# A change to a kernel

A Trainium2 kernel in raw Bass. Each change is traced through the code before it is run; then its result is given, and at the end why.

## The inputs

From the reference program:

~~~python
kernel_name = 'mk_perceiver_d1_seqx_r4_239a18'
~~~

The reference program's inputs, by name, type and shape:

~~~text
x: float32 [16, 64, 1024]
ctx_4096: float32 [16, 1024, 1024]
L0_xattn_x1_scale: float32 [1]
L0_xattn_x1_zp: float32 [1]
L0_xattn_x2_scale: float32 [1]
L0_xattn_x2_zp: float32 [1]
L0_attn_qkv_w: float32 [1024, 3072]
L0_attn_qkv_b: float32 [3072]
L0_attn_out_w: float32 [1024, 1024]
L0_attn_out_b: float32 [1024]
L0_ffn_W: float32 [1024, 1024]
L0_ffn_bias: float32 [1024]
L0_ffn_A: float32 [16, 16, 1024]
L0_ffn_Bf: float32 [16, 1024, 16]
L0_ffn_coeffs: float32 [16]
L0_ffn_scales: float32 [16]
~~~

## The kernel

This version passes the check below. Parts that the changes do not touch are left out, as marked.

~~~python
from contextlib import ExitStack
import numpy as np
import concourse.bass as bass
from concourse import mybir
P = 128
BATCH, SEQ, DM = 16, 64, 1024
CTX = 1024
HEADS, DH = 32, 32
HALF = DH // 2
PAIRS = BATCH // 2
KC = DM // P
NT = 512
RANK = 256
CHUNKS = 2 * CTX // P
GROUPS = 4
HPG = HEADS // GROUPS
EPS = 1e-5
MASK_SEL, MASK_VAL = 51.0, -1304.0
QMAX = 255.0
QMID = 128.0
XSC, WSC, CSC = 64.0, 64.0, 16.0
CODE_BASE = 1024.0
CODE_PAIR = 9.473556003354462e+21
RAW, RING = 2, 6
NEG_RSQRT_MAGIC = 0x5F3759DF - (1 << 22) - (1 << 31)
W_QKV, W_ALL = 24, 32
STATS_LINKS = 11
F32, F16 = mybir.dt.float32, mybir.dt.float16
I32, U8T = mybir.dt.int32, mybir.dt.uint8
ALU = mybir.AluOpType
ACT = mybir.ActivationFunctionType
AX = mybir.AxisListType
C_ID, C_COS, C_SIN, C_SCAL, C_END = 0, 128, 160, 192, 196
H_ID, H_SEL, H_MASK, H_END = 0, 128, 256, 320
def build(nc, x, ctx_in, consts, consts16, scal, qkv_w, out_w, bias_rows, out_bias, ffn_wt, ffn_bias, lora_a, lora_b, lora_w, out):
# ... lines 36 to 38 left out
    x2_dram = nc.dram_tensor("x2_scratch", (PAIRS, P, DM), F32, kind="Internal").ap()
    es = ExitStack()
    with es:
        def sb(name, shape, dt):
            return es.enter_context(nc.sbuf_tensor(name, shape, dt))
        def sem(name):
            return es.enter_context(nc.semaphore(name))
# ... lines 46 to 49 left out
        xa = sb("xa", [P, DM], F32)
# ... lines 51 to 58 left out
        at = sb("at", [P, 5 * DM], F32)
# ... lines 60 to 101 left out
        w32 = wq_l[:, :, :].rearrange("p k n -> p (k n)").bitcast(F32)
        wt = w32[:, 0:8 * DM].rearrange("p (k d) -> p k d", k=KC)
        w16 = wq_h[:, :, :].rearrange("p k n -> p (k n)")
        wf_h = w16[:, 0:8 * DM].rearrange("p (k d) -> p k d", k=KC)
        wf_l = w16[:, 8 * DM:16 * DM].rearrange("p (k d) -> p k d", k=KC)
        fbias = w16[:, 16 * DM:18 * DM].bitcast(F32)
        xs = [w16[:, (18 + 2 * n) * DM:(20 + 2 * n) * DM].bitcast(F32) for n in range(2)]
        wt_early = raw[:, :, :].rearrange("p r (h n) -> p (r h) n", n=NT)
        q1v = q1t[:, :, :, :, :].rearrange("p k b h t -> p (k b h t)")
        spare_code = spare[:, :].bitcast(F16).rearrange("p (h n) -> p h n", h=2)
        la = [[code[:, 2 * j + h, :] for h in range(2)] for j in range(2)]
        lb = [[code[:, 4 + h, :] for h in range(2)], [spare_code[:, h, :] for h in range(2)]]
        lora_stage = [raw[:, 0, :], raw[:, 1, :], q1v.bitcast(F32), lnt[:, :]]
        wt_lnt = lnt[:, :].rearrange("p (u n) -> p u n", u=2)
        yn_h = [xn_h[:, :, :], q1v[:, 0:DM].rearrange("p (k t) -> p k t", k=KC)]
        yn_l = [xn_l[:, :, :], q1v[:, DM:2 * DM].rearrange("p (k t) -> p k t", k=KC)]
        yo = [xa[:, :], outb[:, :]]
        D = [es.enter_context(nc.psum_tensor(f"dense{n}", [P, NT], F32)) for n in range(2)]
        T = [es.enter_context(nc.psum_tensor(f"turn{n}", [P, NT], F32)) for n in range(2)]
        S = [es.enter_context(nc.psum_tensor(f"score{n}", [P, NT], F32)) for n in range(2)]
        XX = es.enter_context(nc.psum_tensor("cross", [P, 2 * NT], F32))
        X = [XX[:, n * NT:(n + 1) * NT] for n in range(2)]
        s_scal = sem("s_scal")
        s_cst = sem("s_cst")
        s_c16 = sem("s_c16")
        s_ones = sem("s_ones")
        s_outb = sem("s_outb")
# ... lines 129 to 156 left out
        s_cp = sem("s_cp")
# ... lines 158 to 180 left out
        s_wt = [sem(f"s_wt{n}") for n in range(5)]
# ... lines 182 to 197 left out
        bias_low_stage = rope[:, 1, :].bitcast(F16)
        def above(value):
            return not isinstance(value, int) or value > 0
        qkt_slot = [0, 2, 1, 3]
        def order(i):
            return (0, 1, 2, 3, 4, 5) if isinstance(i, int) and i == 0 else (0, 2, 1, 3, 4, 5)
        def merge_unit(u):
            return u % KC, slice(u // KC * NT, (u // KC + 1) * NT)
        def wt_unit(u):
            k, cols = merge_unit(u)
            if u < 4:
                return wt_early[:, u, :]
            return wt_lnt[:, u - 4, :] if u < 6 else wt[:, k, cols]
        wt_load = {0: 0, 4: 1, 6: 2, 8: 3, 12: 4}
        def lora_parts(n):
            return la[n] if n < 2 else lb[n - 2]
        def staged(j):
            if j < KC:
                return v_stage[j]
            if j < 2 * KC:
                return o_stage[j - KC]
            if j < W_QKV:
                return value_stage[j - 2 * KC]
            return o_stage[j - W_QKV + 1] if j < W_ALL - 1 else spare_stage
        def chunk0_stage(c):
            return o_stage[c] if c < KC else k_stage[c - KC]
        def chunk1_stage(c):
            if 3 <= c < 7:
                return o_stage[c + 1]
            return slots[c if c < 3 else (c - 7) % 3].rearrange("p (a n) -> p a n", a=2)
        def weight_parts(j):
            kc, col = j % KC, j // KC
            both = wq[:, :, kc, col * DM:(col + 1) * DM] if col < 3 else wo[:, :, kc, :]
            return [both[:, n, :].rearrange("p (a n) -> p a n", a=2) for n in range(2)]
        @block.scalar
        def _(act):
# ... lines 234 to 236 left out
            def bias_high():
                act.wait_ge(s_brow, 48)
                act.activation(bias_t[:, :, :].rearrange("p a n -> p (a n)"), bias_stage, ACT.Copy, scale=WSC).then_inc(s_bhi, 1)
            def weight_hi(j):
                act.wait_ge(s_w[j], 16)
                if 2 * KC <= j < W_QKV:
                    act.wait_ge(s_wlo, j - 2 * KC + 1)
                elif j > W_QKV:
                    act.wait_ge(s_out, 2)
                    act.wait_ge(s_wlo, j)
                act.activation(weight_parts(j)[0], staged(j), ACT.Copy, scale=WSC).then_inc(s_whi, 1)
# ... lines 248 to 266 left out
            def x_high(i, e):
                act.wait_ge(s_xt, 2 * i + e + 1)
                act.activation(xn_h[:, 4 * e:4 * e + 4, :].rearrange("p k t -> p (k t)"), T[e][:, :],
                               ACT.Copy).then_inc(s_xh, 1)
            def a_high(i, e):
                act.wait_ge(s_at, 2 * i + e + 1)
                act.activation(q1t[:, 4 * e:4 * e + 4, :, 0, :],
                               T[e][:, :].rearrange("p (k b t) -> p k b t", k=4, b=2), ACT.Copy).then_inc(s_ah, 1)
            def qk_evac(i, j):
                act.wait_ge(s_qkt, 4 * i + j + 1)
                if j == 0 and not (isinstance(i, int) and i in (0, PAIRS - 1)):
                    act.wait_ge(s_xs, i + 2)
                act.activation(qkt[:, qkt_slot[order(i)[j]], :], T[j % 2][:, :], ACT.Copy).then_inc(s_qke, 1)
            def v_evac(i, n):
                act.wait_ge(s_qkv, 6 * i + 5 + n)
                act.activation(vv[:, n * NT:(n + 1) * NT], D[n][:, :], ACT.Copy, scale=1.0 / (XSC * WSC)).then_inc(s_v, 1)
            def exponent(i, g):
                act.wait_ge(s_sub, 4 * i + g + 1)
                act.activation(pr[:, g % 2, :], pr[:, g % 2, :], ACT.Exp).then_inc(s_exp, 1)
            def p_evac(i, g):
                act.wait_ge(s_pt, 4 * i + g + 1)
                if above(2 * i + g // 2):
                    act.wait_ge(s_pv, 2 * i + g // 2)
                act.activation(pt[:, g % 2, :], T[g % 2][:, :], ACT.Copy).then_inc(s_pte, 1)
            def c_high(i, half):
                act.wait_ge(s_pv, 2 * i + half + 1)
                ms, cols = slice(4 * half, 4 * half + 4), slice(half * NT // 2, (half + 1) * NT // 2)
                for b in range(2):
                    act.activation(c_h[:, ms, b * SEQ:(b + 1) * SEQ], S[b][:, cols].rearrange("p (m t) -> p m t", t=SEQ),
                                   ACT.Copy, scale=CSC).then_inc(s_ch, 1)
            def c_whole(half):
                act.wait_ge(s_pv, half + 1)
                ms, cols = slice(4 * half, 4 * half + 4), slice(half * NT // 2, (half + 1) * NT // 2)
                for b in range(2):
                    act.activation(c_full[:, ms, b * SEQ:(b + 1) * SEQ], S[b][:, cols].rearrange("p (m t) -> p m t", t=SEQ),
                                   ACT.Copy, scale=CSC * WSC).then_inc(s_cl, 1)
            def lora_high(n):
                act.wait_ge(s_lora[n], 16)
                if n == 0:
                    act.wait_ge(s_cmm, CHUNKS * PAIRS)
                if n == 2:
                    act.wait_ge(s_lws, 1)
                act.activation(lora_parts(n)[0], lora_stage[n], ACT.Copy,
                               scale=WSC if n < 2 else lw[:, n - 2, 0:1]).then_inc(s_lhi, 1)
            def merged_high(u):
                k, cols = merge_unit(u)
                if u == 0:
                    act.wait_ge(s_qkv, 6 * PAIRS)
                act.wait_ge(s_wsum, u + 1)
                act.activation(wf_h[:, k, cols], wt_unit(u), ACT.Copy, scale=WSC).then_inc(s_wfh, 1)
            def first_pair():
                def w(*js):
                    for j in js:
                        weight_hi(j)
                def q(*cs):
                    for c in cs:
                        quantise(1, c)
# ... lines 324 to 356 left out
            def next_pair(i, more, late=False):
                def q(*cs):
                    for c in cs:
                        quantise(i + 1, c)
                def w(j):
                    if late:
                        weight_hi(j)
                w(25)
                q(2, 3, 4)
                a_high(i + 1, 0)
                a_high(i + 1, 1)
                w(26)
                q(5, 6)
                w(27)
                qk_evac(i, 0)
                q(7, 8)
                w(28)
                qk_evac(i, 1)
                q(9)
                w(29)
                q(10, 11)
                w(30)
                exponent(i, 0)
                q(12)
                exponent(i, 1)
                q(13)
                qk_evac(i, 2)
                p_evac(i, 0)
                p_evac(i, 1)
                qk_evac(i, 3)
                q(14)
                w(31)
                v_evac(i, 0)
                q(15)
                exponent(i, 2)
                exponent(i, 3)
                c_high(i, 0)
                p_evac(i, 2)
                v_evac(i, 1)
                p_evac(i, 3)
                if more:
                    quantise(i + 2, 0)
                    quantise(i + 2, 1)
                c_high(i, 1)
                x_high(i + 1, 0)
                x_high(i + 1, 1)
            def last_pair(i):
# ... lines 404 to 409 left out
                qk_evac(i, 2)
                p_evac(i, 0)
                p_evac(i, 1)
                qk_evac(i, 3)
                v_evac(i, 0)
                exponent(i, 2)
                exponent(i, 3)
                c_high(i, 0)
                p_evac(i, 2)
                v_evac(i, 1)
                p_evac(i, 3)
                c_high(i, 1)
                for u in range(6):
                    merged_high(u)
            act.wait_ge(s_qc, 1)
            act.wait_ge(s_fill, 1)
            for c in range(4):
                quantise(0, c)
            a_high(0, 0)
            a_high(0, 1)
            bias_high()
            for c in range(4, CHUNKS):
                quantise(0, c)
            a_high(1, 0)
            a_high(1, 1)
# ... lines 435 to 438 left out
            first_pair()
            next_pair(1, True, True)
            with act.Fori(2, PAIRS - 2) as i:
                next_pair(i, True)
            next_pair(PAIRS - 2, False)
            last_pair(PAIRS - 1)
            def y_high(t, s):
                for e in range(2):
                    act.wait_ge(s_yt, 2 * t + e + 1)
                    act.activation(yn_h[s][:, 4 * e:4 * e + 4, :].rearrange("p k t -> p (k t)"), T[e][:, :],
                                   ACT.Copy).then_inc(s_yh, 1)
            y_high(0, 0)
            for u in range(6, 2 * KC):
                merged_high(u)
            y_high(1, 1)
            with act.Fori(1, PAIRS // 2) as j:
                for s in range(2):
                    y_high(2 * j + s, s)
        @block.sync
        def _(sp):
            def load_chunk(i, c):
                if isinstance(i, int) and i == 0:
                    sp.dma_start(chunk0_stage(c), ctx_v[0, c // KC, c % KC, :, :].rearrange("p (a n) -> p a n", a=2)).then_inc(s_ctx0[c], 16)
                    return
                n = c % 3
                if isinstance(i, int) and i == 1:
# ... lines 465 to 472 left out
                    sp.dma_start(chunk1_stage(c), ctx_v[i, c // KC, c % KC, :, :].rearrange("p (a n) -> p a n", a=2)).then_inc(s_ctx0[c], 16)
                    return
                if c == 2:
                    sp.wait_ge(s_xt, 2 * i)
# ... lines 477 to 497 left out
            def store_x2(i):
                sp.wait_ge(s_o, 2 * (i + 1))
                sp.dma_start(x2_dram[i, :, :], xb[:, :]).then_inc(s_st, 16)
# ... lines 501 to 524 left out
            def next_set(i, more):
                for c in range(2, 5):
                    load_chunk(i + 1, c)
                store_x2(i - 1)
                for c in range(5, CHUNKS):
                    load_chunk(i + 1, c)
                if more:
                    load_chunk(i + 2, 0)
                    load_chunk(i + 2, 1)
            with sp.Fori(1, PAIRS - 2) as i:
                next_set(i, True)
            next_set(PAIRS - 2, False)
            sp.wait_ge(s_u8, CHUNKS * PAIRS)
            wt_v = ffn_wt.rearrange("(k p) n -> p k n", p=P)
            def load_wt(n):
                ks = (slice(0, 4), slice(4, 6), slice(6, 8), slice(0, 4), slice(4, 8))[n]
                cols = slice(0, NT) if n < 3 else slice(NT, DM)
                sp.dma_start((wt_early, wt_lnt)[n] if n < 2 else wt[:, ks, cols], wt_v[:, ks, cols]).then_inc(s_wt[n], 16)
            for j in range(2):
                sp.dma_start(lora_stage[j], lora_a[j * P:(j + 1) * P, :]).then_inc(s_lora[j], 16)
            sp.dma_start(lw[:, :, :], lora_w.rearrange("(j p) c -> p j c", p=P)).then_inc(s_lw, 16)
            sp.wait_ge(s_cmm, CHUNKS * PAIRS)
            sp.dma_start(lora_stage[2], lora_b[0:P, :]).then_inc(s_lora[2], 16)
            sp.wait_ge(s_xt, 2 * PAIRS)
            sp.dma_start(lora_stage[3], lora_b[P:2 * P, :]).then_inc(s_lora[3], 16)
            store_x2(PAIRS - 2)
            sp.wait_ge(s_llo, 2)
            load_wt(0)
            sp.wait_ge(s_llo, 4)
            load_wt(1)
            sp.wait_ge(s_qkv, 6 * PAIRS)
            load_wt(2)
            sp.wait_ge(s_st, 32)
            for n in range(2):
                sp.dma_start(xs[n], x2_dram[n, :, :]).then_inc(s_x2[n], 16)
            load_wt(3)
            load_wt(4)
            sp.dma_start(fbias, ffn_bias.rearrange("(a n) -> a n", a=1).to_broadcast([P, DM])).then_inc(s_fb, 16)
            store_x2(PAIRS - 1)
            sp.wait_ge(s_st, 16 * PAIRS)
            def store(t, s):
                for n in range(2):
                    sp.wait_ge(s_res, 2 * t + n + 1)
                    cols = slice(n * NT, (n + 1) * NT)
                    sp.dma_start(out_pair[t, :, cols], yo[s][:, cols]).then_inc(s_end[s], 16)
            with sp.Fori(0, PAIRS // 2 - 1) as j:
                for s in range(2):
                    sp.wait_ge(s_y0, 2 * j + s + 1)
# ... lines 573 to 579 left out
        def _(pool):
            def rows_after_next(i):
                pool.wait_ge(s_sc, 4 * i + 2)
                pool.wait_ge(s_xs, i + 2)
                pool.dma_start(x_early, x_pair[i + 2, :, :]).then_inc(s_x, 16)
# ... lines 585 to 594 left out
            pool.dma_start(outb[:, :], out_bias.rearrange("(a n) -> a n", a=1).to_broadcast([P, DM])).then_inc(s_outb, 16)
            pool.wait_ge(s_cp, 1)
            pool.dma_start(xa[:, :], x_pair[1, :, :]).then_inc(s_x, 16)
            rows_after_next(0)
            with pool.Fori(1, PAIRS - 2) as i:
# ... lines 600 to 602 left out
        def _(dve):
            links = {"base": 0, "n": 0}
            def link(ins):
                links["n"] += 1
                ins.then_inc(s_dv, 1)
                dve.wait_ge(s_dv, links["base"] + links["n"])
# ... lines 609 to 631 left out
            def row_codes(i, src):
                link(dve.tensor_scalar(q8_tile, src, ab[:, 0:1], ab[:, 1:2], ALU.mult, ALU.subtract))
                if above(i):
                    dve.wait_ge(s_at, 2 * i)
                dve.tensor_scalar(d16, q8_tile, QMID, None, ALU.subtract, ALU.add, accum_out=rs1[:, :]).then_inc(s_a, 1)
                dve.wait_ge(s_a, i + 1)
                link(dve.tensor_scalar(rs1[:, :], rs1[:, :], qc[:, 3:4], qc[:, 4:5], ALU.mult, ALU.add))
            def out_base(i):
                if above(16 * i):
                    dve.wait_ge(s_st, 16 * i)
                else:
                    dve.wait_ge(s_outb, 16)
                dve.tensor_tensor(xb[:, :], xa[:, :], outb[:, :], ALU.add).then_inc(s_cp, 1)
            def x_shift(i):
                if isinstance(i, int) and i == 1:
                    dve.wait_ge(s_x, 16)
                    src = xa[:, :]
                else:
                    if above(i):
                        dve.wait_ge(s_cp, i)
                    src = lnt[:, :] if isinstance(i, int) and i == 0 else x_early
                dve.tensor_scalar(xa[:, :], src, rs1[:, :], None, ALU.add).then_inc(s_xs, 1)
                dve.wait_ge(s_xs, i + 1)
            def last_codes():
                c = CHUNKS - 1
                dve.wait_ge(s_ctx0[c], 16)
                dve.wait_ge(s_cmm, c - RING + 1)
                low_bytes = code[:, c % RING, :].bitcast(U8T).rearrange("p (a n b) -> p a n b", a=2, b=2)[:, 1, :, 0]
                dve.tensor_scalar(low_bytes, chunk0_stage(c)[:, 1, :], qc[:, 1:2], z2, ALU.mult, ALU.add).then_inc(s_u8half, 1)
            def norm2(i):
                dve.wait_ge(s_ce, 2 * i + 2)
                mean_rstd(xa[:, :], XSC)
                if isinstance(i, int) and i == 0:
                    dve.tensor_scalar(lnt[:, 0:NT], xa[:, 0:NT], mv[:, 0:1], nw[:, 0:1], ALU.subtract, ALU.mult).then_inc(s_xnhalf, 1)
                    dve.tensor_scalar(lnt[:, NT:DM], xa[:, NT:DM], mv[:, 0:1], nw[:, 0:1], ALU.subtract, ALU.mult).then_inc(s_xn, 1)
                else:
                    dve.tensor_scalar(lnt[:, :], xa[:, :], mv[:, 0:1], nw[:, 0:1], ALU.subtract, ALU.mult).then_inc(s_xn, 1)
            def x_low(i, e):
                dve.wait_ge(s_xh, 2 * i + e + 1)
                dve.tensor_tensor(xn_l[:, 4 * e:4 * e + 4, :].rearrange("p k t -> p (k t)"), T[e][:, :],
                                  xn_h[:, 4 * e:4 * e + 4, :].rearrange("p k t -> p (k t)"), ALU.subtract).then_inc(s_xl, 1)
            def weight_lo(j):
                dve.wait_ge(s_whi, j + 1)
                hi, lo = weight_parts(j)
                dve.scalar_tensor_tensor(lo, staged(j), WSC, hi, ALU.mult, ALU.subtract).then_inc(s_wlo, 1)
            def cross_evac(i, b):
                dve.wait_ge(s_cmm, CHUNKS * i + 8 * (b + 1))
                rows = slice(b * SEQ, (b + 1) * SEQ)
                link(dve.scalar_tensor_tensor(xa[rows, :], XX[0:SEQ, :], qc[0:SEQ, 2:3], xa[rows, :], ALU.mult, ALU.add))
                dve.scalar_tensor_tensor(xa[rows, :], XX[SEQ:P, :], qc[SEQ:P, 2:3], xa[rows, :], ALU.mult, ALU.add).then_inc(s_ce, 1)
            def rotate(i, j):
                dve.wait_ge(s_qkv, 6 * i + j + 1)
                if above(4 * i + j):
                    dve.wait_ge(s_qr, 4 * i + j)
                src = D[j % 2][:, :].rearrange("p (h d) -> p h d", d=DH)
                t1 = rope[:, 0, :].rearrange("p (h d) -> p h d", d=DH)
                t2 = rope[:, 1, :].rearrange("p (h d) -> p h d", d=DH)
                dve.tensor_tensor(t1, src, cosb, ALU.mult)
                dve.tensor_tensor(t2[:, :, 0:HALF], src[:, :, HALF:DH], sin_lo, ALU.mult)
                dve.tensor_tensor(t2[:, :, HALF:DH], src[:, :, 0:HALF], sin_hi, ALU.mult).then_inc(s_rt, 1)
                dve.wait_ge(s_rt, 4 * i + j + 1)
                if above(4 * i + j - 1):
                    dve.wait_ge(s_qkt, 4 * i + j - 1)
                dve.tensor_tensor(rope[:, 2 + j % 2, :], rope[:, 0, :], rope[:, 1, :], ALU.add).then_inc(s_qr, 1)
            def softmax_in(i, g):
                p3 = pr[:, g % 2, :].rearrange("p (h k) -> p h k", k=SEQ)
                s3 = S[g % 2][:, :].rearrange("p (h k) -> p h k", k=SEQ)
                dve.wait_ge(s_sc, 4 * i + g + 1)
                link(dve.tensor_reduce(smx[:, g % 2, :], s3, AX.X, ALU.max))
                if above(4 * i + g - 1):
                    dve.wait_ge(s_pt, 4 * i + g - 1)
                dve.tensor_tensor(p3, s3, smx[:, g % 2, :].unsqueeze(2).to_broadcast([P, HPG, SEQ]),
                                  ALU.subtract).then_inc(s_sub, 1)
            def softmax_out(i, g):
                p3 = pr[:, g % 2, :].rearrange("p (h k) -> p h k", k=SEQ)
                dve.wait_ge(s_exp, 4 * i + g + 1)
                link(dve.tensor_reduce(ssum[:, g % 2, :], p3, AX.X, ALU.add))
                link(dve.reciprocal(ssum[:, g % 2, :], ssum[:, g % 2, :]))
                dve.tensor_tensor(p3, p3, ssum[:, g % 2, :].unsqueeze(2).to_broadcast([P, HPG, SEQ]),
                                  ALU.mult).then_inc(s_p, 1)
            def c_low(i, half):
                ms, cols = slice(4 * half, 4 * half + 4), slice(half * NT // 2, (half + 1) * NT // 2)
                for b in range(2):
                    dve.wait_ge(s_ch, 4 * i + 2 * half + b - 3)
                    tokens = slice(b * SEQ, (b + 1) * SEQ)
                    dve.scalar_tensor_tensor(c_l[:, ms, tokens], S[b][:, cols].rearrange("p (m t) -> p m t", t=SEQ), CSC,
                                             c_h[:, ms, tokens], ALU.mult, ALU.subtract).then_inc(s_cl, 1)
            def out_evac(i, n):
                dve.wait_ge(s_out, 2 * i + n + 1)
                dve.wait_ge(s_cp, i + 1)
                dst = xb[:, n * NT:(n + 1) * NT]
                dve.scalar_tensor_tensor(dst, D[n][:, :], 1.0 / (CSC * WSC), dst, ALU.mult, ALU.add).then_inc(s_o, 1)
            def merged_sum(u):
                dve.wait_ge(s_wf, u + 1)
                if u in wt_load:
                    dve.wait_ge(s_wt[wt_load[u]], 16)
                dve.scalar_tensor_tensor(wt_unit(u), X[u % 2][:, :], 1.0 / (WSC * WSC), wt_unit(u), ALU.mult, ALU.add).then_inc(s_wsum, 1)
            def merged_low(u):
                k, cols = merge_unit(u)
                dve.wait_ge(s_wfh, u + 1)
                dve.scalar_tensor_tensor(wf_l[:, k, cols], wt_unit(u), WSC, wf_h[:, k, cols],
                                         ALU.mult, ALU.subtract).then_inc(s_wfl, 1)
            def merged(*us):
                for u in us:
                    merged_sum(u)
                    if u > 0:
                        merged_low(u - 1)
            def lora_weights():
                dve.wait_ge(s_lw, 16)
                dve.scalar_tensor_tensor(lw[:, :, 0:1], lw[:, :, 0:1], WSC, lw[:, :, 1:2], ALU.mult, ALU.mult).then_inc(s_lws, 1)
                dve.wait_ge(s_lws, 1)
            def lora_low(n):
                dve.wait_ge(s_lhi, n + 1)
                hi, lo = lora_parts(n)
                dve.scalar_tensor_tensor(lo, lora_stage[n], WSC if n < 2 else lw[:, n - 2, 0:1], hi, ALU.mult, ALU.subtract).then_inc(s_llo, 1)
            def first_pair():
                def w(*js):
                    for j in range(*js):
                        weight_lo(j)
# ... lines 751 to 777 left out
            def next_pair(i, more, late=False):
                def w(j):
                    if late:
                        weight_lo(j)
                row_codes(i + 1, x_early)
                w(25)
                rotate(i, 0)
                w(26)
                out_base(i)
                x_shift(i + 1)
                w(27)
                rotate(i, 1)
                w(28)
                w(29)
                softmax_in(i, 0)
                softmax_in(i, 1)
                rotate(i, 2)
                softmax_out(i, 0)
                softmax_out(i, 1)
                w(30)
                rotate(i, 3)
                cross_evac(i + 1, 0)
                if more:
                    row_stats(i + 2, x_early)
                softmax_in(i, 2)
                softmax_in(i, 3)
                w(31)
                softmax_out(i, 2)
                softmax_out(i, 3)
                c_low(i, 0)
                cross_evac(i + 1, 1)
                norm2(i + 1)
                c_low(i, 1)
                x_low(i + 1, 0)
                x_low(i + 1, 1)
                out_evac(i, 0)
                out_evac(i, 1)
            def last_pair(i):
                lora_weights()
                for n in range(4):
                    lora_low(n)
                rotate(i, 0)
                out_base(i)
                rotate(i, 1)
                merged_sum(0)
                merged_sum(1)
                softmax_in(i, 0)
                softmax_in(i, 1)
                rotate(i, 2)
                softmax_out(i, 0)
                softmax_out(i, 1)
                rotate(i, 3)
                merged_sum(2)
                merged_sum(3)
                softmax_in(i, 2)
                softmax_in(i, 3)
                merged_sum(4)
                softmax_out(i, 2)
                softmax_out(i, 3)
                merged_sum(5)
                c_low(i, 0)
                c_low(i, 1)
            link(dve.memset(pick[:, :, :], 0.0))
            for j in range(3):
                dve.memset(pick[32 * j:32 * j + 2, j, :], XSC)
            def bias_low():
                dve.wait_ge(s_bhi, 1)
                dve.scalar_tensor_tensor(bias_low_stage, bias_stage, WSC,
                                         bias_t[:, :, :].rearrange("p a n -> p (a n)"), ALU.mult, ALU.subtract).then_inc(s_bset, 1)
            dve.memset(q1t[:, :, :, 1, :], 1.0).then_inc(s_ones, 1)
            dve.wait_ge(s_scal, 16)
            link(dve.reciprocal(qc[:, 0:1], s1))
            link(dve.reciprocal(qc[:, 1:2], s2))
            link(dve.tensor_tensor(qc[:, 2:3], s1, s2, ALU.mult))
            link(dve.tensor_scalar(qc[:, 3:4], z2, -1.0, -CODE_BASE, ALU.mult, ALU.add))
# ... lines 853 to 872 left out
            def run(i):
                links["base"], links["n"] = start + per_pair * (i - 2), 0
                next_pair(i, True)
                assert links["n"] == per_pair, links["n"]
# ... lines 877 to 883 left out
            last_pair(PAIRS - 1)
            def stats3(s, k):
                dve.wait_ge(s_x2[s], 16 * (k + 1))
                mean_rstd(xs[s], XSC)
            def apply3(t, s):
                if isinstance(t, int) and t == 0:
                    dve.wait_ge(s_xt, 2 * PAIRS)
                    dve.wait_ge(s_wfl, 6)
                else:
                    dve.wait_ge(s_yt, 2 * t)
                dve.tensor_scalar(lnt[:, :], xs[s], mv[:, 0:1], nw[:, 0:1], ALU.subtract, ALU.mult).then_inc(s_n3, 1)
            def residual(t, s, k):
                dve.wait_ge(s_fb, 16)
                dve.wait_ge(s_cp, PAIRS)
                if above(32 * k):
                    dve.wait_ge(s_end[s], 32 * k)
                dve.tensor_tensor(yo[s], xs[s], fbias, ALU.add).then_inc(s_y0, 1)
            def y_low(t, s):
                for e in range(2):
                    dve.wait_ge(s_yh, 2 * t + e + 1)
                    dve.tensor_tensor(yn_l[s][:, 4 * e:4 * e + 4, :].rearrange("p k t -> p (k t)"), T[e][:, :],
                                      yn_h[s][:, 4 * e:4 * e + 4, :].rearrange("p k t -> p (k t)"),
                                      ALU.subtract).then_inc(s_yl, 1)
            def y_evac(t, s, n):
                dve.wait_ge(s_ffn, 2 * t + n + 1)
                if n == 0:
                    dve.wait_ge(s_y0, t + 1)
                cols = slice(n * NT, (n + 1) * NT)
                dve.scalar_tensor_tensor(yo[s][:, cols], D[n][:, :], 1.0 / (XSC * WSC), yo[s][:, cols],
                                         ALU.mult, ALU.add).then_inc(s_res, 1)
            for u in range(4):
                merged_low(u)
            stats3(0, 0)
            merged_low(4)
            merged_low(5)
            apply3(0, 0)
            merged_sum(6)
            merged_sum(7)
            out_evac(PAIRS - 1, 0)
            merged_low(6)
            merged_low(7)
            merged_sum(8)
            y_low(0, 0)
            merged_sum(9)
            merged_low(8)
            out_evac(PAIRS - 1, 1)
            merged(10, 11)
            residual(0, 0, 0)
            merged(12)
            stats3(1, 0)
            merged(13, 14, 15)
            merged_low(2 * KC - 1)
            apply3(1, 1)
            residual(1, 1, 0)
            start2 = links["base"] + links["n"]
            per_two = 2 * STATS_LINKS
            def two(j, last):
                links["base"], links["n"] = start2 + per_two * j, 0
                for s in range(2):
                    t = 2 * j + s
                    y_evac(t, s, 0)
                    if s == 0 or not last:
                        y_low(t + 1, 1 - s)
                    if not last:
                        stats3(s, j + 1)
                        apply3(t + 2, s)
                    y_evac(t, s, 1)
                    if not last:
                        dve.wait_ge(s_res, 2 * t + 2)
                        residual(t + 2, s, j + 1)
                assert last or links["n"] == per_two, links["n"]
# ... lines 955 to 958 left out
        def _(pe):
            def turn(bank, src, e, done):
                for k in range(4):
                    c = (4 * e + k) * P
                    ins = pe.transpose(bank[:, k * P:(k + 1) * P], src[:, c:c + P], ident)
                ins.then_inc(done, 1)
            def dense(bank, a_h, a_l, w_h, w_l, col, started, done, between={}, due=None, last=None):
                for k in range(KC):
                    if due:
                        due(k)
                    w_hi, w_lo = w_h[:, k, col:col + NT], w_l[:, k, col:col + NT]
                    pe.matmul(bank[:, :], a_h[:, k, :], w_hi, start=(k == 0 and not started), stop=False)
                    pe.matmul(bank[:, :], a_h[:, k, :], w_lo, start=False, stop=False)
                    ins = pe.matmul(bank[:, :], a_l[:, k, :], w_hi, start=False, stop=(k == KC - 1 and not last))
                    if k == KC - 1:
                        if last:
                            last()
                        else:
                            ins.then_inc(done, 1)
                    for step in between.get(k, ()):
                        step()
            def bias(n, begins):
                rows = slice(32 * (n % 3), 32 * (n % 3) + 32)
                return pe.matmul(D[begins][:, :], pick[rows, n % 3, 0:1].to_broadcast([32, P]), bias_t[rows, n // 3, :],
                                 start=bool(begins), stop=not begins)
            def first_bias(b, n):
                pe.matmul(D[b][:, :], pick[:, n % 3, 0:1].to_broadcast([P, P]), bias_t[:, n // 3, :], start=True, stop=False)
            def two_biases(i, j):
                bias(order(i)[j], 0).then_inc(s_qkv, 1)
                bias(order(i)[j + 1], 1)
# ... lines 989 to 1004 left out
            def a_turn(i, e):
                for k in range(4):
                    c = (4 * e + k) * P
                    ins = pe.matmul(T[e][:, k * P:(k + 1) * P], d16[:, c:c + P], ident16, start=True, stop=True)
                ins.then_inc(s_at, 1)
            def qk_turn(i, j):
                pe.wait_ge(s_qr, 4 * i + j + 1)
                turn(T[j % 2], rope[:, 2 + j % 2, :], 0, s_qkt)
            def tiles_due(start):
                return lambda n: pe.wait_ge(s_wlo, start + n + 1)
            def qkv(i, j, between={}, due=None):
                n = order(i)[j]
                if j == 0 and above(2 * i - 1):
                    pe.wait_ge(s_o, 2 * i - 1)
                elif j in (2, 4):
                    pe.wait_ge(s_rt, 4 * i + j - 1)
                def both_biases():
                    if j == 0:
                        if above(2 * i):
                            pe.wait_ge(s_o, 2 * i)
                    else:
                        pe.wait_ge(s_rt, 4 * i + j)
                    two_biases(i, j)
                dense(D[j % 2], xn_h, xn_l, wq_h, wq_l, n * NT, j % 2 == 1, s_qkv, between, due, both_biases if j % 2 == 0 else None)
            def next_codes(i):
                pe.wait_ge(s_a, i + 1)
                for e in range(2):
                    a_turn(i, e)
            def scores(i, half):
                done = 3 + half if isinstance(i, int) and i == 0 else 2 * half + 2
                pe.wait_ge(s_qke, 4 * i + done)
# ... lines 1036 to 1042 left out
                for m in range(4):
                    for b in range(2):
                        c, col = m * P + b * SEQ, (2 * m + b) * SEQ
                        for g in range(GROUPS):
# ... lines 1047 to 1050 left out
                            if m == 3 and b == 1 and par:
                                ins.then_inc(s_sc, 1)
            def p_turn(i, g):
                pe.wait_ge(s_p, 4 * i + g + 1)
                turn(T[g % 2], pr[:, g % 2, :], 0, s_pt)
            def values_due(i, half):
                pe.wait_ge(s_v, 2 * i + half + 1)
                pe.wait_ge(s_pte, 4 * i + 2 * half + 2)
                if half:
                    pe.wait_ge(s_cl, 4 * i + 2)
                else:
                    pe.wait_ge(s_sub, 4 * i + 4)
            def values(i, half):
                for m in range(4 * half, 4 * half + 4):
                    for b in range(2):
# ... lines 1066 to 1070 left out
                ins.then_inc(s_pv, 1)
            def project(i, n, half, between={}):
                if half == 0:
                    pe.wait_ge(s_v, 2 * i + n + 1)
                if n == 0:
                    pe.wait_ge(s_cl, 4 * i + 2 * half + 2)
                    if isinstance(i, int) and i == 1:
                        pe.wait_ge(s_wlo, W_QKV + 4 * half + 4)
                cols = slice(n * NT, (n + 1) * NT)
                for k in range(4 * half, 4 * half + 4):
                    pe.matmul(D[n][:, :], c_h[:, k, :], wo_h[:, k, cols], start=(k == 0), stop=False)
                    pe.matmul(D[n][:, :], c_h[:, k, :], wo_l[:, k, cols], start=False, stop=False)
                    ins = pe.matmul(D[n][:, :], c_l[:, k, :], wo_h[:, k, cols], start=False, stop=(k == KC - 1))
                    if k == KC - 1:
                        ins.then_inc(s_out, 1)
                    for step in between.get(k, ()):
                        step()
            def project_whole(n, half, between={}):
                if half == 0:
                    pe.wait_ge(s_v, n + 1)
# ... lines 1091 to 1100 left out
            def x_turn(i, first=False):
                if first:
                    pe.wait_ge(s_xnhalf, 1)
                else:
                    pe.wait_ge(s_xn, i + 1)
                for e in range(2):
                    if first:
                        pe.wait_ge(s_ah, 4)
                        if e:
                            pe.wait_ge(s_xn, 1)
                    else:
                        pe.wait_ge(s_pte, 4 * i - 1 + e)
                    turn(T[e], lnt, e, s_xt)
            def merge(u):
                k, cols = merge_unit(u)
                if u == 0:
                    pe.wait_ge(s_llo, 4)
                    pe.wait_ge(s_ce, 2 * PAIRS)
                if u >= 2:
                    pe.wait_ge(s_wsum, u - 1)
                rank_rows = slice(k * P, (k + 1) * P)
                for j in range(2):
                    pe.matmul(X[u % 2][:, :], la[j][0][:, rank_rows], lb[j][0][:, cols], start=(j == 0), stop=False)
                    pe.matmul(X[u % 2][:, :], la[j][0][:, rank_rows], lb[j][1][:, cols], start=False, stop=False)
                    ins = pe.matmul(X[u % 2][:, :], la[j][1][:, rank_rows], lb[j][0][:, cols], start=False, stop=(j == 1))
                ins.then_inc(s_wf, 1)
            def y_turn(t):
                pe.wait_ge(s_n3, t + 1)
                for e in range(2):
                    if isinstance(t, int) and t == 0:
                        pe.wait_ge(s_pte, 4 * PAIRS)
                    else:
                        pe.wait_ge(s_yl, 2 * t - 1 + e)
                    turn(T[e], lnt, e, s_yt)
            def at(step, *args):
                return lambda: step(*args)
            def turned(i, j):
                pe.wait_ge(s_qke, 4 * i + j + 1)
            def evacuated(i, g):
                pe.wait_ge(s_pte, 4 * i + g + 1)
            def started(j):
                if j > 1:
                    pe.wait_ge(s_rt, j - 1)
                first_bias(j % 2, order(0)[j])
            def high(j, ks, rows, due=None, between={}):
                n = order(0)[j]
                for k in ks:
                    if due:
                        due(k)
                    for a in rows:
                        pe.matmul(D[j % 2][:, :], a[:, k, :], wq_h[:, k, n * NT:(n + 1) * NT], start=False, stop=False)
                    for step in between.get(k, ()):
                        step()
            def low(j, due=None, between={}):
                n = order(0)[j]
                for k in range(KC):
# ... lines 1157 to 1163 left out
            def high_due(start):
                return lambda k: pe.wait_ge(s_whi, start + k + 1)
            def first_pair():
                def c(*cs):
                    for n in cs:
                        chunk(1, n)
                def rows_high(k):
                    if k % 4 == 0:
                        pe.wait_ge(s_xh, k // 4 + 1)
                    pe.wait_ge(s_whi, k + 1)
                def rows_low(k):
                    pe.wait_ge(s_xl, k // 4 + 1)
# ... lines 1176 to 1188 left out
                started(4)
                high(4, range(KC), both, high_due(2 * KC), {3: [at(turned, 0, 0), at(qk_turn, 0, 2)], 6: [at(c, 0)], 7: [at(turned, 0, 1), at(qk_turn, 0, 3)]})
                started(5)
                high(5, range(KC), both, None, {1: [at(c, 1)], 2: [at(scores, 0, 0)], 4: [at(c, 2)], 5: [at(c, 3)], 7: [at(c, 4)]})
                low(4, tiles_due(2 * KC), {2: [at(c, 5)], 4: [at(scores, 0, 1)], 5: [at(c, 6)]})
                low(5, None, {0: [at(turned, 0, 2), at(p_turn, 0, 0)], 3: [at(c, 7)], 5: [at(p_turn, 0, 1)]})
                values_due(0, 0)
                values(0, 0)
                project_whole(0, 0, {1: [at(c, 8)], 2: [at(c, 9), at(evacuated, 0, 0), at(p_turn, 0, 2)], 3: [at(c, 10), at(evacuated, 0, 1), at(p_turn, 0, 3)]})
                project_whole(1, 0, {0: [at(c, 11)], 1: [at(c, 12)], 2: [at(c, 13), at(values_due, 0, 1)], 3: [at(values, 0, 1), at(c, 14)]})
                c(15)
                project_whole(0, 1, {7: [at(x_turn, 1)]})
                project_whole(1, 1)
            def next_pair(i, ahead):
                def c(*cs):
                    for n in cs:
                        if ahead:
                            chunk(i + 1, n)
                def m(u):
                    if not ahead:
                        merge(u)
                def codes_turned(e):
                    if ahead:
                        pe.wait_ge(s_ah, 2 * i + 3 + e)
                pe.wait_ge(s_xl, 2 * i + 2)
                qkv(i, 0, {5: [at(next_codes, i + 1)]} if ahead else {})
                qkv(i, 1, {0: [at(c, 0)], 2: [at(c, 1)], 4: [at(codes_turned, 0), at(qk_turn, i, 0)], 5: [at(c, 2), at(m, 0)], 7: [at(c, 3)]})
                qkv(i, 2, {1: [at(c, 4)], 3: [at(codes_turned, 1), at(qk_turn, i, 1)], 4: [at(c, 5), at(m, 1)], 6: [at(scores, i, 0)], 7: [at(c, 6)]})
                qkv(i, 3, {1: [at(c, 7)], 2: [at(m, 2)], 5: [at(turned, i, 0), at(qk_turn, i, 2)], 6: [at(turned, i, 2), at(p_turn, i, 0)], 7: [at(p_turn, i, 1)]})
                qkv(i, 4, {1: [at(m, 3)], 4: [at(evacuated, i, 1), at(qk_turn, i, 3)], 6: [at(c, 8)], 7: [at(c, 9)]})
                qkv(i, 5, {0: [at(scores, i, 1)], 1: [at(c, 10, 11), at(m, 4)], 2: [at(c, 12, 13), at(m, 5)], 3: [at(c, 14, 15), at(values_due, i, 0)], 4: [at(values, i, 0)],
                           6: [at(evacuated, i, 0), at(p_turn, i, 2)], 7: [at(p_turn, i, 3)]})
                project(i, 0, 0, {2: [at(values_due, i, 1)], 3: [at(values, i, 1)]})
                project(i, 1, 0)
                if ahead:
                    x_turn(i + 1)
                else:
                    merge(6)
                    merge(7)
                project(i, 0, 1)
                project(i, 1, 1)
            pe.wait_ge(s_c16, 16)
            next_codes(0)
            pe.wait_ge(s_ones, 1)
            for n in range(CHUNKS):
                chunk(0, n)
            pe.wait_ge(s_ah, 2)
            next_codes(1)
            pe.wait_ge(s_cst, 16)
            pe.wait_ge(s_blo, 48)
            started(0)
            started(1)
            x_turn(0, first=True)
            first_pair()
            next_pair(1, True)
            with pe.Fori(2, PAIRS - 1) as i:
                next_pair(i, True)
            next_pair(PAIRS - 1, False)
            y_turn(0)
            for u in range(8, 12):
                merge(u)
            def ffn(t, s, n, first=False):
                if n == 0:
                    pe.wait_ge(s_yl, 2 * t + 2)
                if first:
                    pe.wait_ge(s_o, 2 * PAIRS - 1 + n)
                    pe.wait_ge(s_wfl, KC * (n + 1))
                else:
                    pe.wait_ge(s_res, 2 * t - 1 + n)
                between = {k: [at(merge, 12 + k)] for k in range(4)} if first and n == 0 else {}
                if first and n == 1:
                    between = {4: [at(y_turn, 1)]}
                dense(D[n], yn_h[s], yn_l[s], wf_h, wf_l, n * NT, False, s_ffn, between)
            def two(j, first, last):
                for s in range(2):
                    t = 2 * j + s
                    ffn(t, s, 0, first and s == 0)
                    if (s == 0 or not last) and not (first and s == 0):
                        y_turn(t + 1)
                    ffn(t, s, 1, first and s == 0)
            two(0, True, False)
            with pe.Fori(1, PAIRS // 2 - 1) as j:
                two(j, False, False)
            two(PAIRS // 2 - 1, False, True)
def _constants():
    t = np.arange(P) % SEQ
    inv = (1.0 / (np.float32(10000.0) ** (np.arange(HALF, dtype=np.float32) / np.float32(HALF)))).astype(np.float32)
    ang = t.astype(np.float32)[:, None] * inv[None, :]
    scale = np.float32(DH ** -0.25 / (XSC * WSC))
    cos, sin = np.cos(ang).astype(np.float32) * scale, np.sin(ang).astype(np.float32) * scale
    return np.concatenate([np.eye(P, dtype=np.float32), cos, cos, -sin, sin], axis=1)
def _constants16():
    t = np.arange(P)
    hidden = np.arange(SEQ)[None, :] > (t % SEQ)[:, None]
    mask = np.where(hidden, MASK_VAL, 0.0)
    row_of = np.where(t[:, None] % SEQ == t[None, :] % SEQ, MASK_SEL, 0.0)
    return np.concatenate([np.eye(P), row_of, mask], axis=1).astype(np.float16)
def kernel(**inputs):
# ... lines 1287 to 1309 left out
    args = [nc.dram_tensor(f"in_{k}", v.shape, mybir.dt.from_np(v.dtype), kind="ExternalInput").ap()
            for k, v in arrays.items()]
    result = nc.dram_tensor("result", (BATCH, SEQ, DM), F32, kind="ExternalOutput").ap()
# ... lines 1313 to 1316 left out
~~~

## The check

Each version is built for the chip and then run in the instruction-level simulator with its race detector on. The run must end, and the outputs must be finite and agree with the reference within bounds. A version can fail by a data race, a semaphore race, a deadlock, NaN or inf, wrong values, a read of memory that it has not written, or a refusal by the build. The simulator fills memory that was never written with NaN and refuses most reads of bytes that still belong to an earlier tile.

## Change 1, to the kernel above

~~~diff
--- before.py
+++ after.py
@@ -113,6 +113,8 @@
         lb = [[code[:, 4 + h, :] for h in range(2)], [spare_code[:, h, :] for h in range(2)]]
         lora_stage = [raw[:, 0, :], raw[:, 1, :], q1v.bitcast(F32), lnt[:, :]]
         wt_lnt = lnt[:, :].rearrange("p (u n) -> p u n", u=2)
+        wt_xa = xa[:, :].rearrange("p (u n) -> p u n", u=2)
+        wt_q1t = q1v.bitcast(F32).rearrange("p (u n) -> p u n", u=2)
         yn_h = [xn_h[:, :, :], q1v[:, 0:DM].rearrange("p (k t) -> p k t", k=KC)]
         yn_l = [xn_l[:, :, :], q1v[:, DM:2 * DM].rearrange("p (k t) -> p k t", k=KC)]
         yo = [xa[:, :], outb[:, :]]
@@ -207,8 +209,10 @@
             k, cols = merge_unit(u)
             if u < 4:
                 return wt_early[:, u, :]
-            return wt_lnt[:, u - 4, :] if u < 6 else wt[:, k, cols]
-        wt_load = {0: 0, 4: 1, 6: 2, 8: 3, 12: 4}
+            if u < 10:
+                return (wt_lnt, wt_xa, wt_q1t)[(u - 4) // 2][:, u % 2, :]
+            return wt[:, k, cols]
+        wt_load = {0: 0, 4: 1, 6: 2, 8: 3, 10: 4}
         def lora_parts(n):
             return la[n] if n < 2 else lb[n - 2]
         def staged(j):
@@ -419,7 +423,7 @@
                 v_evac(i, 1)
                 p_evac(i, 3)
                 c_high(i, 1)
-                for u in range(6):
+                for u in range(10):
                     merged_high(u)
             act.wait_ge(s_qc, 1)
             act.wait_ge(s_fill, 1)
@@ -448,7 +452,7 @@
                     act.activation(yn_h[s][:, 4 * e:4 * e + 4, :].rearrange("p k t -> p (k t)"), T[e][:, :],
                                    ACT.Copy).then_inc(s_yh, 1)
             y_high(0, 0)
-            for u in range(6, 2 * KC):
+            for u in range(10, 2 * KC):
                 merged_high(u)
             y_high(1, 1)
             with act.Fori(1, PAIRS // 2) as j:
@@ -537,9 +541,9 @@
             sp.wait_ge(s_u8, CHUNKS * PAIRS)
             wt_v = ffn_wt.rearrange("(k p) n -> p k n", p=P)
             def load_wt(n):
-                ks = (slice(0, 4), slice(4, 6), slice(6, 8), slice(0, 4), slice(4, 8))[n]
+                ks = (slice(0, 4), slice(4, 6), slice(6, 8), slice(0, 2), slice(2, 8))[n]
                 cols = slice(0, NT) if n < 3 else slice(NT, DM)
-                sp.dma_start((wt_early, wt_lnt)[n] if n < 2 else wt[:, ks, cols], wt_v[:, ks, cols]).then_inc(s_wt[n], 16)
+                sp.dma_start((wt_early, wt_lnt, wt_xa, wt_q1t)[n] if n < 4 else wt[:, ks, cols], wt_v[:, ks, cols]).then_inc(s_wt[n], 16)
             for j in range(2):
                 sp.dma_start(lora_stage[j], lora_a[j * P:(j + 1) * P, :]).then_inc(s_lora[j], 16)
             sp.dma_start(lw[:, :, :], lora_w.rearrange("(j p) c -> p j c", p=P)).then_inc(s_lw, 16)
@@ -552,12 +556,13 @@
             load_wt(0)
             sp.wait_ge(s_llo, 4)
             load_wt(1)
+            load_wt(3)
+            sp.wait_ge(s_cp, PAIRS)
+            load_wt(2)
             sp.wait_ge(s_qkv, 6 * PAIRS)
-            load_wt(2)
             sp.wait_ge(s_st, 32)
             for n in range(2):
                 sp.dma_start(xs[n], x2_dram[n, :, :]).then_inc(s_x2[n], 16)
-            load_wt(3)
             load_wt(4)
             sp.dma_start(fbias, ffn_bias.rearrange("(a n) -> a n", a=1).to_broadcast([P, DM])).then_inc(s_fb, 16)
             store_x2(PAIRS - 1)
@@ -824,18 +829,22 @@
                 softmax_in(i, 0)
                 softmax_in(i, 1)
                 rotate(i, 2)
+                merged_sum(2)
                 softmax_out(i, 0)
                 softmax_out(i, 1)
                 rotate(i, 3)
-                merged_sum(2)
                 merged_sum(3)
+                merged_sum(4)
+                merged_sum(5)
                 softmax_in(i, 2)
                 softmax_in(i, 3)
-                merged_sum(4)
+                merged_sum(6)
                 softmax_out(i, 2)
                 softmax_out(i, 3)
-                merged_sum(5)
+                merged_sum(7)
+                merged_sum(8)
                 c_low(i, 0)
+                merged_sum(9)
                 c_low(i, 1)
             link(dve.memset(pick[:, :, :], 0.0))
             for j in range(3):
@@ -917,23 +926,24 @@
             merged_low(4)
             merged_low(5)
             apply3(0, 0)
-            merged_sum(6)
-            merged_sum(7)
+            merged_low(6)
             out_evac(PAIRS - 1, 0)
-            merged_low(6)
             merged_low(7)
-            merged_sum(8)
+            merged_low(8)
+            merged_low(9)
+            merged_sum(10)
             y_low(0, 0)
-            merged_sum(9)
-            merged_low(8)
+            merged_sum(11)
+            merged_low(10)
             out_evac(PAIRS - 1, 1)
-            merged(10, 11)
+            merged(12)
+            merged(13)
+            merged(14)
+            merged(15)
+            merged_low(2 * KC - 1)
+            stats3(1, 0)
+            apply3(1, 1)
             residual(0, 0, 0)
-            merged(12)
-            stats3(1, 0)
-            merged(13, 14, 15)
-            merged_low(2 * KC - 1)
-            apply3(1, 1)
             residual(1, 1, 0)
             start2 = links["base"] + links["n"]
             per_two = 2 * STATS_LINKS
@@ -1212,19 +1222,18 @@
                         pe.wait_ge(s_ah, 2 * i + 3 + e)
                 pe.wait_ge(s_xl, 2 * i + 2)
                 qkv(i, 0, {5: [at(next_codes, i + 1)]} if ahead else {})
-                qkv(i, 1, {0: [at(c, 0)], 2: [at(c, 1)], 4: [at(codes_turned, 0), at(qk_turn, i, 0)], 5: [at(c, 2), at(m, 0)], 7: [at(c, 3)]})
-                qkv(i, 2, {1: [at(c, 4)], 3: [at(codes_turned, 1), at(qk_turn, i, 1)], 4: [at(c, 5), at(m, 1)], 6: [at(scores, i, 0)], 7: [at(c, 6)]})
+                qkv(i, 1, {0: [at(c, 0)], 2: [at(c, 1)], 4: [at(codes_turned, 0), at(qk_turn, i, 0)], 5: [at(c, 2), at(m, 0)], 7: [at(c, 3), at(m, 1)]})
+                qkv(i, 2, {1: [at(c, 4)], 3: [at(codes_turned, 1), at(qk_turn, i, 1)], 4: [at(c, 5)], 6: [at(scores, i, 0)], 7: [at(c, 6)]})
                 qkv(i, 3, {1: [at(c, 7)], 2: [at(m, 2)], 5: [at(turned, i, 0), at(qk_turn, i, 2)], 6: [at(turned, i, 2), at(p_turn, i, 0)], 7: [at(p_turn, i, 1)]})
-                qkv(i, 4, {1: [at(m, 3)], 4: [at(evacuated, i, 1), at(qk_turn, i, 3)], 6: [at(c, 8)], 7: [at(c, 9)]})
-                qkv(i, 5, {0: [at(scores, i, 1)], 1: [at(c, 10, 11), at(m, 4)], 2: [at(c, 12, 13), at(m, 5)], 3: [at(c, 14, 15), at(values_due, i, 0)], 4: [at(values, i, 0)],
-                           6: [at(evacuated, i, 0), at(p_turn, i, 2)], 7: [at(p_turn, i, 3)]})
-                project(i, 0, 0, {2: [at(values_due, i, 1)], 3: [at(values, i, 1)]})
+                qkv(i, 4, {0: [at(m, 3)], 3: [at(m, 4)], 4: [at(evacuated, i, 1), at(qk_turn, i, 3)], 6: [at(c, 8), at(m, 5)], 7: [at(c, 9)]})
+                qkv(i, 5, {0: [at(scores, i, 1)], 1: [at(c, 10, 11)], 2: [at(c, 12, 13), at(m, 6)], 3: [at(c, 14, 15), at(values_due, i, 0)], 4: [at(values, i, 0)],
+                           5: [at(m, 7)], 6: [at(evacuated, i, 0), at(p_turn, i, 2)], 7: [at(p_turn, i, 3)]})
+                project(i, 0, 0, {0: [at(m, 8)], 2: [at(values_due, i, 1)], 3: [at(values, i, 1)]})
                 project(i, 1, 0)
                 if ahead:
                     x_turn(i + 1)
                 else:
-                    merge(6)
-                    merge(7)
+                    merge(9)
                 project(i, 0, 1)
                 project(i, 1, 1)
             pe.wait_ge(s_c16, 16)
@@ -1245,7 +1254,7 @@
                 next_pair(i, True)
             next_pair(PAIRS - 1, False)
             y_turn(0)
-            for u in range(8, 12):
+            for u in range(10, 12):
                 merge(u)
             def ffn(t, s, n, first=False):
                 if n == 0:
@@ -1257,7 +1266,7 @@
                     pe.wait_ge(s_res, 2 * t - 1 + n)
                 between = {k: [at(merge, 12 + k)] for k in range(4)} if first and n == 0 else {}
                 if first and n == 1:
-                    between = {4: [at(y_turn, 1)]}
+                    between = {7: [at(y_turn, 1)]}
                 dense(D[n], yn_h[s], yn_l[s], wf_h, wf_l, n * NT, False, s_ffn, between)
             def two(j, first, last):
                 for s in range(2):
~~~

### Trace

1. Hunks, in diff order.
 - New views `wt_xa` (over `xa`) and `wt_q1t` (over `q1v`, F32), each two halves of NT columns.
 - `wt_unit`: units 6,7 move to `xa`, 8,9 to `q1t`. `wt_load` keys its last load at 10.
 - ACT `last_pair` runs `merged_high` for 0..9, and the tail runs 10..15.
 - SP `load_wt`: loads 2 and 3 go to the new views, load 4 covers ks 2..7. Loads 3 and 2 are issued before the `s_qkv` wait, load 2 behind `s_cp >= PAIRS`.
 - DVE `last_pair`: `merged_sum` 2..9 placed anew, and the DVE tail reordered (`merged_low`, `stats3(1, 0)`, `apply3(1, 1)`, `residual(0, 0, 0)`).
 - PE `next_pair`: `m(1)`..`m(8)` placed anew in `between`, with `merge(9)` replacing `merge(6)`, `merge(7)`. The tail merges 10,11 and `y_turn(1)` moves to k=7. Banks X[0], X[1]; semaphores s_wf, s_wsum.

2. Do the unit indices match the loads? Unit 6 gives (6-4)//2=1, `wt_xa[:, 0, :]`; unit 7 gives `wt_xa[:, 1, :]`. Load 2 has ks 6..7, columns 0..511, and `merge_unit(6)` is k=6 in the low columns. Units 8,9 give `wt_q1t` halves 0,1; load 3 has ks 0..1, columns 512..1023, matching k=0,1. Units 10..15 are k=2..7, which is load 4. All agree.

3. Is `xa` free when load 2 lands? Its last reader in pair 7 is `out_base(7)`, `dve.tensor_tensor(xb[:, :], xa[:, :], outb[:, :], ALU.add).then_inc(s_cp, 1)`, which makes s_cp 8. SP waits `sp.wait_ge(s_cp, PAIRS)` with PAIRS=8. The `cross_evac` and `norm2` uses came earlier on DVE. The next writer, `residual(0, 0, 0)`, now follows `merged_low(15)` on DVE. ACT's `merged_high(6)` and `(7)` read is covered too, since `merged_low(6)` and `(7)` wait s_wfh 7 and 8. Closed.

4. Is `q1t` free for load 3? It last held lora stage 2, read by `lora_high(2)` and `lora_low(2)`; SP waits `s_llo, 4` first. The chunk matmuls ended before `s_cmm >= CHUNKS * PAIRS`, which gated that stage. The later writer `y_high(1, 1)` waits s_yt 3, hence `y_turn(1)`, hence s_n3 2 from `apply3(1, 1)`, behind `merged_low(9)`. Closed.

5. Can the PE and DVE orders of the last pair (i=7) both advance? The DVE order is rotate 0, out_base, rotate 1, sums 0,1, softmax_in 0,1, rotate 2, sum 2, softmax_out 0,1, rotate 3, sums 3,4,5, softmax_in 2,3, sum 6, softmax_out 2,3, sums 7,8, c_low 0, sum 9, c_low 1. Each sum u waits `dve.wait_ge(s_wf, u + 1)`; each merge u >= 2 waits `pe.wait_ge(s_wsum, u - 1)`.
 - m0, m1 are in qkv 1 at k=5,7, and k=7 comes after the s_qkv increment, so rotate 1 gets 6*7+2=44. Sums 0,1 run.
 - m2 in qkv 3, k=2 needs s_wsum 1, which sum 0 gives. Sum 2 runs before softmax_out 0, and `p_turn` 0 at k=6 comes later on PE. No cycle.
 - m3 in qkv 4, k=0 needs s_wsum 2; m4 at k=3 needs 3 (sum 2). `qk_turn` 3 at k=4 needs rotate 3, which precedes sum 3 on DVE. m5 at k=6 needs 4 (sum 3, fed by m3). Fine.

6. qkv 5: `scores` 1 at k=0 is partly left out, and its printed wait is s_qke. Sums 3..5 have their merges already, so DVE reaches softmax_in 2. m6 at k=2 needs s_wsum 5 (sum 4). `values_due(7, 0)` needs s_sub 32, given by softmax_in 3. m7 at k=5 needs s_wsum 6 (sum 5). `p_turn` 2 at k=6 needs softmax_out 2, after sum 6, whose merge was at k=2. Sum 7 has its merge from k=5. This stretch moves.

7. Next, is m8 reachable when sum 8 asks for it? DVE stands at `merged_sum(8)`, waiting `s_wf >= 9`. The ninth increment comes from `merge(8)`, placed as `project(i, 0, 0, {0: [at(m, 8)], ...})`. Inside `project`, before any k:
 `if n == 0: pe.wait_ge(s_cl, 4 * i + 2 * half + 2)`
 For i=7, half=0 this is s_cl >= 30. The `between` steps run only after the k=0 matmuls, behind that wait.

8. Who takes s_cl to 30? Pair 0 adds 4 through `c_whole` (two halves, two b each). Each pair 1..6 adds 4 through `c_low`, giving 4+24=28 before pair 7. The 29th and 30th come from `c_low(7, 0)`. On DVE that call stands after `merged_sum(7)`, `merged_sum(8)`. `c_low`'s own offset, `s_ch, 4 * i + 2 * half + b - 3`, confirms that pair 0 has none on DVE (it gives 1 at i=1).

9. Could something else break the loop? In pair 7 ACT uses `c_high`, which increments s_ch, not s_cl. s_wf is incremented in `merge` alone, and PE has called only merges 0..7, so s_wf is 8. The queues are in order: DVE cannot pass its wait at sum 8 to reach `c_low(7, 0)`, and PE cannot pass its s_cl wait to reach `merge(8)`. In the earlier order the last sum before `c_low(i, 0)` was sum 5, fed by a merge in qkv 5, ahead of `project`. The cycle is PE waits s_cl 30 → DVE `c_low(7, 0)` → DVE waits s_wf 9 → PE `merge(8)`.

10. The remaining places. ACT's `merged_high` 0..9 follows `c_high(7, 1)`, so it does not hold up the attention work. `merge(9)` needs s_wsum 8, and sum 9 comes after c_low 0; PE reaches it after `values_due(7, 1)`, which needs `s_cl >= 30` only. That placement would have been sound. In the tail, `y_turn(1)` at k=7 waits s_n3 2, and `apply3(1, 1)` waits s_yt 2; merges 12..15 come from `ffn(0, 0, 0)`, which needs y_low(0, 0) and s_wfl 8, both ahead of sum 12 on DVE. No second cycle is seen there. No operand becomes illegal: SBUF F32 views and PSUM banks X as before.

11. Weighing: memory reuse in the new views is ordered. The mutual wait in steps 7 to 9 rests wholly on printed lines and holds on every schedule, and it is met before any tail code. The forecast is a hang in the last pair, with PE stopped at s_cl >= 30 and DVE at s_wf >= 9.

Verdict before the run: it deadlocks (chance of passing: 2 in 100).

### Result

The version deadlocked.

~~~text
DeadlockException: Deadlock detected!
simulate(): machine quiescent with 37 timeline(s) still parked — deadlock:
  core 0 I-1131: parked on SemWait { wait: SyncWait { sync_type: semaphore, id: 198, ant_name: Some("s_o"), wait_mode: sem_ge_imm, wait_value: Some(16), wait_reg: None }, receive_overhead_ns: 0 }
  core 0 I-2331: parked on SemWait { wait: SyncWait { sync_type: semaphore, id: 214, ant_name: Some("s_wf"), wait_mode: sem_ge_imm, wait_value: Some(9), wait_reg: None }, receive_overhead_ns: 11 }
  core 0 I-4598: parked on SemWait { wait: SyncWait { sync_type: semaphore, id: 196, ant_name: Some("s_cl"), wait_mode: sem_ge_imm, wait_value: Some(30), wait_reg: None }, receive_overhead_ns: 29 }
~~~

## Trying a fix

Steps 7 to 9 found it: `s_cl` 30 is PE in `project(7, 0, 0)`, `s_wf` 9 is DVE at `merged_sum(8)`, and `s_o` 16 is SP's `store_x2(PAIRS - 1)`, waiting downstream. Moving `c_low(i, 0)` ahead of sum 8 supplies 30 and keeps every merge placement.

~~~diff
--- before.py
+++ after.py
@@ -843,6 +843,6 @@
                 softmax_out(i, 3)
                 merged_sum(7)
+                c_low(i, 0)
                 merged_sum(8)
-                c_low(i, 0)
                 merged_sum(9)
                 c_low(i, 1)
~~~

`c_low(7, 0)` needs `s_ch` 25 and 26 from `c_high(7, 0)`, fed by `values(7, 0)` before `project`. PE then passes 30; merges 8 and 9 need `s_wsum` 7 and 8, from sums 6 and 7. Sum 9 precedes `c_low(7, 1)`, while `merge(9)` precedes the wait for `s_cl` 32. No count or buffer changes. The remaining risk is a race or wait in the reordered tail, which had not run; its printed waits look sound. Chance of passing: 90 in 100.

The patched version passed the check.

The run confirms that the last pair and the reordered tail finish with the moved call; it was not run on a chip. The patch cures the fault, since the increments that take `s_cl` to 30 no longer depend on `merge(8)`. It gives up only the place of sum 8 before `c_low(i, 0)`; every merge stays where the change put it. Moving `at(m, 8)` to the end of `qkv(i, 5, ...)` would be another place, untested.

## Why change 1 failed

The deciding rule comes from the code's waits and queue order: each in-order stream stops at its first unmet wait, so a producer call behind that wait cannot feed the other stream. The original kernel ran only sums 0 to 5 before `c_low(i, 0)`, with merges 0 to 5 all before `project`. A chip would hang too: the Trainium skill's page on debugging hangs lists an unsatisfiable set of semaphore waits as a cause.

The trace in hindsight. Steps 7 to 9 decided it.

Step 1 is false where it counts `m(2)` among the merges placed anew: it stays in `qkv(i, 3, ...)` at k=2, where step 5 puts it. It is false too where it counts `merged_sum(3)` among the sums placed anew: that call stays between `rotate(i, 3)` and `softmax_in(i, 2)`. Step 3 is false where it calls `residual(0, 0, 0)` the next writer of `xa` after load 2: `merged_sum(6)` and `merged_sum(7)` write their units there in place first. Its conclusion survives, since `merged_sum(6)` waits for load 2, and both sums come ahead of `residual(0, 0, 0)` on DVE with the `s_wfh` waits of `merged_low(6)` and `merged_low(7)` in between, whose increments ACT makes behind its `s_wsum` waits for those sums. Step 10 is false where it says `values_due(7, 1)` "needs `s_cl >= 30` only": it also waits `s_v` >= 16 and `s_pte` >= 32. Its conclusion on `merge(9)` survives, since neither wait depends on `merged_sum(9)`.

Step 8's count for pair 0 rests partly on left-out lines of `first_pair`; the parked wait at 30 agrees with the total of 28. Step 11's "rests wholly on printed lines" is therefore too strong.

The patched version's pass bears out in the simulator what steps 3, 4 and 10 concluded: buffer reuse in `xa` and `q1t` is ordered, `merge(9)` is soundly placed, and the tail has no second cycle.

To carry over. When work that waits on another in-order engine is moved ahead of a producer call, find where the other engine issues what it waits for, including the waits at the head of the function whose `between` steps carry it, and check that none needs that producer call.
